# W1 turned by whole-batch PE transposes through a six-bank ring, and the block-diagonal matrices filled by masked multiplies instead of a cleared buffer

A Trainium2 kernel in raw Bass, reviewed for correctness before it was run.

## The reference

~~~python
import numpy as np
import jax
import jax.numpy as jnp
def _softmax(x, axis=-1):
    return jax.nn.softmax(x, axis=axis)
def _gelu(x):
    return jax.nn.gelu(x, approximate=True)
def _silu(x):
    return jax.nn.silu(x)
def _sigmoid(x):
    return jax.nn.sigmoid(x)
def _layernorm(x, axis=-1, eps=1e-05):
    m = jnp.mean(x, axis=axis, keepdims=True)
    v = jnp.var(x, axis=axis, keepdims=True)
    return (x - m) / jnp.sqrt(v + eps)
def _scatter_add(tgt, idx, src, axis=0):
    return tgt.at[idx].add(src)
def _segment_sum(src, seg, n):
    return jax.ops.segment_sum(src, seg, n)
kernel_name = 'mk_cond_resid_d2_seqx_r4_4a8c89'
def setup_inputs(seed: int=0):
    np.random.seed(seed)
    _w = jnp.asarray
    def _rec_inputs():
        import jax
        import jax.numpy as jnp
        _rk = jax.random.key(seed)
        x = -7.109e-05 + 0.9999 * jax.random.normal(jax.random.fold_in(_rk, 1), (128, 64, 512), jnp.float32)
        _lenS = 64 - jax.random.randint(jax.random.fold_in(_rk, 7), (128,), 0, max(1, 64 // 4) + 1, jnp.int32)
        _lenS2 = 64 - jax.random.randint(jax.random.fold_in(_rk, 8), (128,), 0, max(1, 64 // 4) + 1, jnp.int32)
        itok_B_0_7 = jax.random.randint(jax.random.fold_in(_rk, 11), (128,), 0, 8, jnp.int32)
        itok_B_1_198 = jax.random.randint(jax.random.fold_in(_rk, 12), (128,), 1, 199, jnp.int32)
        return (x, itok_B_0_7, itok_B_1_198)
    x, itok_B_0_7, itok_B_1_198 = _rec_inputs()
    def _L0_cond_setup():
        import jax, jax.numpy as jnp
        import numpy as np
        B, C, D, T, N_SUBJECTS = (128, 64, 64, 512, 8)
        key = jax.random.key(seed)
        kx, ks, kw = jax.random.split(key, 3)
        x = jax.random.normal(kx, (B, C, T), dtype=jnp.float32)
        subjects = jax.random.randint(ks, (B,), 0, N_SUBJECTS, dtype=jnp.int64)
        weights = jax.random.normal(kw, (N_SUBJECTS, C, D), dtype=jnp.float32) * (1.0 / C ** 0.5)
        return {'x': x, 'subjects': subjects, 'weights': weights}
    _L0_cond_all = _L0_cond_setup()
    _L0_cond_in = {k: v for k, v in _L0_cond_all.items() if k in ('weights',)}
    del _L0_cond_all
    def _L1_cond_setup():
        import jax, jax.numpy as jnp
        import numpy as np
        B, C, T = (128, 64, 512)
        S, D = (200, 64)
        key = jax.random.key(seed)
        k1, k2, k3 = jax.random.split(key, 3)
        x = jax.random.normal(k1, (B, C, T), dtype=jnp.float32)
        conditions = jax.random.randint(k2, (B,), 0, S, dtype=jnp.int64)
        weights = jax.random.normal(k3, (S, C, D), dtype=jnp.float32) / jnp.sqrt(jnp.float32(C))
        return {'x': x, 'conditions': conditions, 'weights': weights}
    _L1_cond_all = _L1_cond_setup()
    _L1_cond_in = {k: v for k, v in _L1_cond_all.items() if k in ('weights',)}
    del _L1_cond_all
    return {'x': x, 'itok_B_0_7': itok_B_0_7, 'itok_B_1_198': itok_B_1_198, 'L0_cond_weights': _L0_cond_in['weights'], 'L1_cond_weights': _L1_cond_in['weights']}
def reference(x, itok_B_0_7, itok_B_1_198, L0_cond_weights, L1_cond_weights):
    import jax
    import jax.numpy as jnp
    def _L0_cond_ref(x, subjects, weights):
        import jax, jax.numpy as jnp
        import numpy as np
        B, C, D, T, N_SUBJECTS = (128, 64, 64, 512, 8)
        w = weights[subjects]
        out = jnp.einsum('bct,bcd->bdt', x, w)
        return out
    def _L1_cond_ref(x, conditions, weights):
        import jax, jax.numpy as jnp
        import numpy as np
        B, C, T = (128, 64, 512)
        S, D = (200, 64)
        w = weights[conditions]
        return jnp.einsum('bct,bcd->bdt', x, w)
    x = x + _L0_cond_ref(x, itok_B_0_7, L0_cond_weights)
    x = x + _L1_cond_ref(x, itok_B_1_198, L1_cond_weights)
    return x
_drawn_inputs = setup_inputs
def setup_inputs(seed=0):
    import zlib
    import numpy as np
    out = dict(_drawn_inputs(seed))
    spreads = {}
    factors = {}
    for name, (base, spread) in spreads.items():
        noise = np.random.default_rng([zlib.crc32(name.encode()), seed]).standard_normal(out[name].shape)
        drawn = base * np.exp(spread * noise) if base else spread * noise
        out[name] = jnp.asarray(drawn.astype(out[name].dtype))
    for name, factor in factors.items():
        out[name] = (out[name] * factor).astype(out[name].dtype)
    return out
~~~

## The kernel before

This version passed the check below.

~~~python
import concourse.bass as bass
from concourse import mybir
from contextlib import ExitStack
def kernel_body(
    nc: bass.Bass,
    x_dram: bass.AP,
    subject_dram: bass.AP,
    cond_dram: bass.AP,
    w0_dram: bass.AP,
    w1_dram: bass.AP,
    out_dram: bass.AP,
):
    fp32 = mybir.dt.float32
    i32 = mybir.dt.int32
    ALU = mybir.AluOpType
    B, C, T = x_dram.shape
    S0 = w0_dram.shape[0]
    P = 2 * C
    J = 2
    Q = C // J
    SLOT = 4
    SLOTS = B // SLOT
    UNIT = 2 * SLOT
    UNITS = B // UNIT
    BANK = 512
    assert B == P and T == BANK and UNIT * C == BANK
    ROWS = S0 * C // P
    BLOCKS = [(0, 1), (1, 1), (2, 2), (4, 2), (6, 2), (8, 4), (12, 4)]
    M_COLUMNS = 4
    M_RING = 8
    M_BANK = 6
    Y_RING = 3
    TURN = 8
    TURNS = C // TURN
    W1_RING = 4
    EARLY = 2
    POOL = mybir.EngineType.Pool
    DVE = mybir.EngineType.DVE
    HALVES = [slice(0, C), slice(C, P)]
    QUARTERS = [slice(r * Q, (r + 1) * Q) for r in range(SLOT)]
    x_view = x_dram.rearrange("(s b) (p j) t -> (b p) s (j t)", b=SLOT, j=J)
    out_view = out_dram.rearrange("(s b) (q i) t -> (b q) s (i t)", b=SLOT, i=J)
    ctx = ExitStack()
    with ctx:
        def sb(name, shape, dt):
            return ctx.enter_context(nc.sbuf_tensor(name, shape, dt))
        def sem(name):
            return ctx.enter_context(nc.semaphore(name))
        xy = sb("xy", [P, SLOTS, J * T], fp32)
        w0_rows = sb("w0_rows", [P, ROWS, C], fp32)
        w0t = sb("w0t", [P, S0 * C], fp32)
        w1_rows = sb("w1_rows", [B, C, C], fp32)
        w1 = sb("w1", [P, UNITS * SLOT, C], fp32)
        w0b = sb("w0b", [P, UNITS * SLOT, C], fp32)
        m_diag = sb("m_diag", [P, 2, M_RING, J, P], fp32)
        ident = sb("ident", [P, P], fp32)
        cond = sb("cond", [B, 1], i32)
        subjects = sb("subjects", [1, B], i32)
        psum = ctx.enter_context(nc.psum_tensor("psum", [P, 8, BANK], fp32))
        w0_psum = psum[0:C, 7, :]
        s_cond = sem("s_cond")
        s_subjects = sem("s_subjects")
        s_w0_rows = sem("s_w0_rows")
        s_gather = sem("s_gather")
        s_gather_sent = sem("s_gather_sent")
        s_m_clear = sem("s_m_clear")
        s_zeros = sem("s_zeros")
        s_ident = sem("s_ident")
        s_w0_turned = sem("s_w0_turned")
        s_w0t = sem("s_w0t")
        s_w1_plus = sem("s_w1_plus")
        s_w1_turned = sem("s_w1_turned")
        s_w1_v = sem("s_w1_v")
        s_w1_s = sem("s_w1_s")
        s_w0b = sem("s_w0b")
        s_w0b_early = sem("s_w0b_early")
        s_m_psum = sem("s_m_psum")
        s_m_v = sem("s_m_v")
        s_m_s = sem("s_m_s")
        s_y_psum = sem("s_y_psum")
        s_y_v = sem("s_y_v")
        s_y_s = sem("s_y_s")
        s_x = [sem(f"s_x{n}") for n in range(UNITS)]
        s_out = [sem(f"s_out{n}") for n in range(UNITS)]
        block = ctx.enter_context(nc.Block())
        @block.sync
        def _(sp):
            def load(s, n):
                sp.dma_start(xy[:, s:s + n, :], x_view[:, s:s + n, :]).then_inc(s_x[s // 2], 16)
            sp.dma_start(cond[:, :], cond_dram.rearrange("(b o) -> b o", o=1)).then_inc(s_cond, 16)
            load(0, 2)
            load(2, 1)
            sp.wait_ge(s_gather_sent, 1)
            load(3, 1)
            for v in range(2, UNITS):
                load(2 * v, 2)
            for v in range(UNITS):
                sp.wait_ge(s_y_v, 4 * (v + 1))
                sp.wait_ge(s_y_s, 4 * (v + 1))
                sp.dma_start(out_view[:, 2 * v:2 * v + 2, :], xy[:, 2 * v:2 * v + 2, :]).then_inc(s_out[v], 16)
            for v in range(UNITS):
                sp.wait_ge(s_out[v], 16)
        @block.gpsimd
        def _(pool):
            nc.gpsimd.memset(ident[:, :], 0.0).then_inc(s_zeros, 1)
            pool.wait_ge(s_zeros, 1)
            nc.gpsimd.affine_select(out=ident[:, :], in_=ident[:, :], compare_op=ALU.not_equal, fill=1.0,
                                    base=0, pattern=[[-1, P]], channel_multiplier=1).then_inc(s_ident, 1)
            pool.wait_ge(s_cond, 16)
            nc.gpsimd.indirect_dma_start(
                out=w1_rows[:, :, :].rearrange("b d e -> b (d e)"), out_offset=None,
                in_=w1_dram.rearrange("s d e -> s (d e)"),
                in_offset=bass.IndirectOffsetOnAxis(ap=cond[:, 0:1], axis=0),
                engine_sem=s_gather_sent).then_inc(s_gather, 16)
            pool.wait_ge(s_subjects, 16)
            for first in range(EARLY * UNIT, B, 2 * UNIT):
                _, picked = nc.values_load_multi_w_load_instructions(
                    subjects[0:1, first:first + 2 * UNIT], engines=(POOL,), min_val=0, max_val=S0 - 1,
                    skip_runtime_bounds_check_because="subjects index the 8 matrices")
                if first == EARLY * UNIT:
                    pool.wait_ge(s_gather, 16)
                    pool.wait_ge(s_w0t, 4)
                for n in range(2 * UNIT):
                    v, odd, r = (first + n) // UNIT, n // SLOT % 2, n % SLOT
                    nc.gpsimd.tensor_copy(w0b[HALVES[odd], v * SLOT + r, :],
                                          w0t[HALVES[odd], bass.ds(picked[n] * C, C)]).then_inc(s_w0b, 1)
        @block.tensor
        def _(pe):
            pe.wait_ge(s_ident, 1)
            pe.wait_ge(s_w0_rows, 16)
            for z in range(ROWS):
                last = nc.tensor.transpose(w0_psum[:, z * P:(z + 1) * P], w0_rows[:, z, :], ident[:, :])
            last.then_inc(s_w0_turned, 1)
            of = ident[:, :].rearrange("q (v o r) -> q o v r", o=2, r=SLOT)
            pe.wait_ge(s_w1_plus, 1)
            for n in range(TURNS):
                if n >= W1_RING:
                    before = n - W1_RING
                    pe.wait_ge((s_w1_v, s_w1_s)[before % 2], before // 2 + 1)
                for z in range(TURN):
                    for odd, rows in enumerate(HALVES):
                        last = nc.tensor.matmul(psum[rows, n % W1_RING, z * C:(z + 1) * C],
                                                w1_rows[:, :, n * TURN + z], of[:, odd, :, :],
                                                start=True, stop=True)
                last.then_inc(s_w1_turned, 1)
            def products(k):
                first, n = BLOCKS[k]
                if first + n <= EARLY:
                    pe.wait_ge(s_w0b_early, UNIT * (first + n))
                else:
                    pe.wait_ge(s_w0b, UNIT * (first + n - EARLY))
                if k >= 1:
                    pe.wait_ge(s_m_v, SLOT * k)
                    pe.wait_ge(s_m_s, SLOT * k)
                for v in range(first, first + n):
                    for j in range(J):
                        for r in range(SLOT):
                            for odd, rows in enumerate(HALVES):
                                at = (v % M_COLUMNS * J + j) * C
                                last = nc.tensor.matmul(psum[QUARTERS[r], M_BANK + odd, at:at + C],
                                                        w0b[rows, v * SLOT + r, j * Q:(j + 1) * Q],
                                                        w1[rows, v * SLOT + r, :], start=True, stop=True)
                last.then_inc(s_m_psum, 1)
            def apply(k):
                first, n = BLOCKS[k]
                pe.wait_ge(s_m_v, SLOT * (k + 1))
                pe.wait_ge(s_m_s, SLOT * (k + 1))
                for s in range(2 * first, 2 * (first + n)):
                    v, odd = s // 2, s % 2
                    pe.wait_ge(s_x[v], 32 if v == 1 else 16)
                    if s >= Y_RING:
                        pe.wait_ge(s_y_v, 2 * (s - Y_RING + 1))
                        pe.wait_ge(s_y_s, 2 * (s - Y_RING + 1))
                    for j in range(J):
                        for h, rows in enumerate(HALVES):
                            last = nc.tensor.matmul(psum[:, 2 * (s % Y_RING) + h, :],
                                                    m_diag[rows, odd, v % M_RING, j, :],
                                                    xy[rows, s, j * T:(j + 1) * T],
                                                    start=j == 0, stop=j == J - 1)
                    last.then_inc(s_y_psum, 1)
            pe.wait_ge(s_w1_v, TURNS // 2)
            pe.wait_ge(s_w1_s, TURNS // 2)
            products(0)
            for k in range(len(BLOCKS)):
                if k + 1 < len(BLOCKS):
                    products(k + 1)
                apply(k)
        def copy_w1(eng, copy, done, n):
            eng.wait_ge(s_w1_turned, n + 1)
            part = slice(n * TURN // J, (n + 1) * TURN // J)
            copy(w1[:, :, :].rearrange("q p (i e) -> q p i e", i=J)[:, :, :, part],
                 psum[:, n % W1_RING, :].rearrange("q (y i p) -> q p i y", i=J, p=UNITS * SLOT)).then_inc(done, 1)
        def copy_m(eng, copy, done, odd, k):
            first, n = BLOCKS[k]
            eng.wait_ge(s_m_psum, k + 1)
            if first + n > M_RING:
                eng.wait_ge(s_y_psum, 2 * (first + n - M_RING))
            at = first % M_COLUMNS * J * C
            for r, rows in enumerate(QUARTERS):
                to = m_diag[rows, odd, first % M_RING:first % M_RING + n, :, :].rearrange(
                    "q v j (i b e) -> q b (v j) i e", i=J, b=2)
                copy(to[:, r % 2, :, :, :],
                     psum[rows, M_BANK + odd, at:at + n * J * C].rearrange("q (w i e) -> q w i e", i=J, e=Q)
                     ).then_inc(done, 1)
        def copy_y(eng, copy, done, i, s):
            eng.wait_ge(s_y_psum, s + 1)
            for h, rows in enumerate(HALVES):
                copy(xy[rows, s, i * T:(i + 1) * T], psum[HALVES[i], 2 * (s % Y_RING) + h, :]).then_inc(done, 1)
        def copies(eng, copy, w1_done, m_done, y_done, odd):
            for n in range(odd, TURNS, 2):
                copy_w1(eng, copy, w1_done, n)
            eng.wait_ge(s_m_clear, 1)
            copy_m(eng, copy, m_done, odd, 0)
            copy_m(eng, copy, m_done, odd, 1)
            for k, (first, n) in enumerate(BLOCKS):
                for s in range(2 * first, 2 * (first + n)):
                    copy_y(eng, copy, y_done, odd, s)
                if k + 2 < len(BLOCKS):
                    copy_m(eng, copy, m_done, odd, k + 2)
        @block.vector
        def _(dve):
            dve.wait_ge(s_gather_sent, 1)
            nc.vector.memset(m_diag[:, :, :, :, :], 0.0).then_inc(s_m_clear, 1)
            dve.wait_ge(s_ident, 1)
            dve.wait_ge(s_subjects, 16)
            dve.wait_ge(s_w0_turned, 1)
            turned = w0_psum.rearrange("q (y j s k) -> q j s k y", y=J, j=J, s=S0)
            one = ident[0:C, 0:C].rearrange("q (o k y j) -> q j o k y", o=1, y=J, j=J)
            for rows in HALVES:
                for j in range(J):
                    nc.vector.tensor_tensor(
                        w0t[rows, :].rearrange("q (s j k y) -> q j s k y", s=S0, j=J, y=J)[:, j, :, :, :],
                        turned[:, j, :, :, :],
                        one[:, j, :, :, :].to_broadcast((C, S0, Q // J, J)), ALU.add).then_inc(s_w0t, 1)
            _, picked = nc.values_load_multi_w_load_instructions(
                subjects[0:1, 0:EARLY * UNIT], engines=(DVE,), min_val=0, max_val=S0 - 1,
                skip_runtime_bounds_check_because="subjects index the 8 matrices")
            dve.wait_ge(s_w0t, 4)
            for n in range(EARLY * UNIT):
                v, odd, r = n // UNIT, n // SLOT % 2, n % SLOT
                nc.vector.tensor_copy(w0b[HALVES[odd], v * SLOT + r, :],
                                      w0t[HALVES[odd], bass.ds(picked[n] * C, C)]).then_inc(s_w0b_early, 1)
            dve.wait_ge(s_gather, 16)
            diagonal = w1_rows[:, :, :].rearrange("b d e -> b (d e)")[:, ::C + 1]
            nc.vector.tensor_scalar_add(diagonal, diagonal, 1.0).then_inc(s_w1_plus, 1)
            copies(dve, nc.vector.tensor_copy, s_w1_v, s_m_v, s_y_v, 0)
        @block.scalar
        def _(act):
            act.dma_start(w0_rows[:, :, :], w0_dram.rearrange("s (k j) d -> (s k) j d", j=ROWS)
                          ).then_inc(s_w0_rows, 16)
            act.dma_start(subjects[:, :], subject_dram.rearrange("(o b) -> o b", o=1)).then_inc(s_subjects, 16)
            copies(act, nc.scalar.copy, s_w1_s, s_m_s, s_y_s, 1)
_INS = ['x', 'itok_B_0_7', 'itok_B_1_198', 'L0_cond_weights', 'L1_cond_weights']
_OUTS = [((128, 64, 512), 'float32')]
def kernel(**inputs):
    import numpy as _np
    import concourse.bacc as _bacc
    from concourse import mybir as _mybir
    from concourse.bass_utils import run_bass_kernel_spmd as _run
    nc = _bacc.Bacc("TRN2", target_bir_lowering=False, num_devices=1)
    arrays, args = {}, []
    for name in _INS:
        a = _np.ascontiguousarray(inputs[name])
        arrays[f"in_{name}_dram"] = a
        args.append(nc.dram_tensor(f"in_{name}_dram", a.shape, _mybir.dt.from_np(a.dtype), kind="ExternalInput").ap())
    for i, (shape, dtype) in enumerate(_OUTS):
        dt = _mybir.dt.from_np(_np.dtype(dtype))
        args.append(nc.dram_tensor(f"out_{i}_dram", shape, dt, kind="ExternalOutput").ap())
    kernel_body(nc, *args)
    r = _run(nc, [arrays], core_ids=[0])
    got = tuple(r.results[0][f"out_{i}_dram"] for i in range(len(_OUTS)))
    return got[0]
~~~

## The change

The kernel folds both residual layers into one matrix per batch, (I+W0)(I+W1), and applies it to x through block-diagonal stationary operands. This version turns W1 with full 128-column transposes, four columns of W1 per PSUM bank over six banks, and leaves the split of even and odd output channels to the later PSUM read. It drops the large `m_diag` memset: two full-height multiplies by a 0/1 per-partition mask write both the blocks and the zeros. That replaces four 32-partition copies per block and engine with two 128-partition instructions.

~~~diff
--- before.py
+++ after.py
@@ -29,11 +29,11 @@
     M_COLUMNS = 4
     M_RING = 8
     M_BANK = 6
     Y_RING = 3
-    TURN = 8
+    TURN = 4
     TURNS = C // TURN
-    W1_RING = 4
+    W1_RING = 6
     EARLY = 2
     POOL = mybir.EngineType.Pool
     DVE = mybir.EngineType.DVE
     HALVES = [slice(0, C), slice(C, P)]
@@ -53,8 +53,9 @@
         w1 = sb("w1", [P, UNITS * SLOT, C], fp32)
         w0b = sb("w0b", [P, UNITS * SLOT, C], fp32)
         m_diag = sb("m_diag", [P, 2, M_RING, J, P], fp32)
         ident = sb("ident", [P, P], fp32)
+        mask = sb("mask", [P, 2], fp32)
         cond = sb("cond", [B, 1], i32)
         subjects = sb("subjects", [1, B], i32)
         psum = ctx.enter_context(nc.psum_tensor("psum", [P, 8, BANK], fp32))
         w0_psum = psum[0:C, 7, :]
@@ -62,9 +63,9 @@
         s_subjects = sem("s_subjects")
         s_w0_rows = sem("s_w0_rows")
         s_gather = sem("s_gather")
         s_gather_sent = sem("s_gather_sent")
-        s_m_clear = sem("s_m_clear")
+        s_mask = sem("s_mask")
         s_zeros = sem("s_zeros")
         s_ident = sem("s_ident")
         s_w0_turned = sem("s_w0_turned")
         s_w0t = sem("s_w0t")
@@ -105,8 +106,13 @@
             nc.gpsimd.memset(ident[:, :], 0.0).then_inc(s_zeros, 1)
             pool.wait_ge(s_zeros, 1)
             nc.gpsimd.affine_select(out=ident[:, :], in_=ident[:, :], compare_op=ALU.not_equal, fill=1.0,
                                     base=0, pattern=[[-1, P]], channel_multiplier=1).then_inc(s_ident, 1)
+            nc.gpsimd.memset(mask[:, :], 0.0).then_inc(s_zeros, 1)
+            pool.wait_ge(s_zeros, 2)
+            for r, rows in enumerate(QUARTERS):
+                nc.gpsimd.memset(mask[rows, r % 2:r % 2 + 1], 1.0).then_inc(s_mask, 1)
+            pool.wait_ge(s_mask, SLOT)
             pool.wait_ge(s_cond, 16)
             nc.gpsimd.indirect_dma_start(
                 out=w1_rows[:, :, :].rearrange("b d e -> b (d e)"), out_offset=None,
                 in_=w1_dram.rearrange("s d e -> s (d e)"),
@@ -130,29 +136,26 @@
             pe.wait_ge(s_w0_rows, 16)
             for z in range(ROWS):
                 last = nc.tensor.transpose(w0_psum[:, z * P:(z + 1) * P], w0_rows[:, z, :], ident[:, :])
             last.then_inc(s_w0_turned, 1)
-            of = ident[:, :].rearrange("q (v o r) -> q o v r", o=2, r=SLOT)
             pe.wait_ge(s_w1_plus, 1)
             for n in range(TURNS):
                 if n >= W1_RING:
                     before = n - W1_RING
-                    pe.wait_ge((s_w1_v, s_w1_s)[before % 2], before // 2 + 1)
+                    pe.wait_ge((s_w1_v, s_w1_s)[before % 2], 2 * (before // 2 + 1))
                 for z in range(TURN):
-                    for odd, rows in enumerate(HALVES):
-                        last = nc.tensor.matmul(psum[rows, n % W1_RING, z * C:(z + 1) * C],
-                                                w1_rows[:, :, n * TURN + z], of[:, odd, :, :],
-                                                start=True, stop=True)
+                    last = nc.tensor.transpose(psum[0:C, n % W1_RING, z * B:(z + 1) * B],
+                                               w1_rows[:, :, n * TURN + z], ident[:, :])
                 last.then_inc(s_w1_turned, 1)
             def products(k):
                 first, n = BLOCKS[k]
                 if first + n <= EARLY:
                     pe.wait_ge(s_w0b_early, UNIT * (first + n))
                 else:
                     pe.wait_ge(s_w0b, UNIT * (first + n - EARLY))
                 if k >= 1:
-                    pe.wait_ge(s_m_v, SLOT * k)
-                    pe.wait_ge(s_m_s, SLOT * k)
+                    pe.wait_ge(s_m_v, 2 * k)
+                    pe.wait_ge(s_m_s, 2 * k)
                 for v in range(first, first + n):
                     for j in range(J):
                         for r in range(SLOT):
                             for odd, rows in enumerate(HALVES):
@@ -162,10 +165,10 @@
                                                         w1[rows, v * SLOT + r, :], start=True, stop=True)
                 last.then_inc(s_m_psum, 1)
             def apply(k):
                 first, n = BLOCKS[k]
-                pe.wait_ge(s_m_v, SLOT * (k + 1))
-                pe.wait_ge(s_m_s, SLOT * (k + 1))
+                pe.wait_ge(s_m_v, 2 * (k + 1))
+                pe.wait_ge(s_m_s, 2 * (k + 1))
                 for s in range(2 * first, 2 * (first + n)):
                     v, odd = s // 2, s % 2
                     pe.wait_ge(s_x[v], 32 if v == 1 else 16)
                     if s >= Y_RING:
@@ -177,51 +180,50 @@
                                                     m_diag[rows, odd, v % M_RING, j, :],
                                                     xy[rows, s, j * T:(j + 1) * T],
                                                     start=j == 0, stop=j == J - 1)
                     last.then_inc(s_y_psum, 1)
-            pe.wait_ge(s_w1_v, TURNS // 2)
-            pe.wait_ge(s_w1_s, TURNS // 2)
+            pe.wait_ge(s_w1_v, TURNS)
+            pe.wait_ge(s_w1_s, TURNS)
             products(0)
             for k in range(len(BLOCKS)):
                 if k + 1 < len(BLOCKS):
                     products(k + 1)
                 apply(k)
         def copy_w1(eng, copy, done, n):
             eng.wait_ge(s_w1_turned, n + 1)
-            part = slice(n * TURN // J, (n + 1) * TURN // J)
-            copy(w1[:, :, :].rearrange("q p (i e) -> q p i e", i=J)[:, :, :, part],
-                 psum[:, n % W1_RING, :].rearrange("q (y i p) -> q p i y", i=J, p=UNITS * SLOT)).then_inc(done, 1)
-        def copy_m(eng, copy, done, odd, k):
+            turned = psum[0:C, n % W1_RING, :].rearrange("q (k v o r) -> q o v r k", k=TURN, o=2, r=SLOT)
+            for odd, rows in enumerate(HALVES):
+                copy(w1[rows, :, n * TURN:(n + 1) * TURN].rearrange("q (v r) k -> q v r k", r=SLOT),
+                     turned[:, odd, :, :, :]).then_inc(done, 1)
+        def copy_m(eng, scale, done, odd, k):
             first, n = BLOCKS[k]
             eng.wait_ge(s_m_psum, k + 1)
             if first + n > M_RING:
                 eng.wait_ge(s_y_psum, 2 * (first + n - M_RING))
             at = first % M_COLUMNS * J * C
-            for r, rows in enumerate(QUARTERS):
-                to = m_diag[rows, odd, first % M_RING:first % M_RING + n, :, :].rearrange(
-                    "q v j (i b e) -> q b (v j) i e", i=J, b=2)
-                copy(to[:, r % 2, :, :, :],
-                     psum[rows, M_BANK + odd, at:at + n * J * C].rearrange("q (w i e) -> q w i e", i=J, e=Q)
-                     ).then_inc(done, 1)
+            to = m_diag[:, odd, first % M_RING:first % M_RING + n, :, :].rearrange(
+                "q v j (i b e) -> q b (v j) i e", i=J, b=2)
+            for b in range(2):
+                scale(to[:, b, :, :, :],
+                      psum[:, M_BANK + odd, at:at + n * J * C].rearrange("q (w e i) -> q w i e", i=J, e=Q),
+                      mask[:, b:b + 1]).then_inc(done, 1)
         def copy_y(eng, copy, done, i, s):
             eng.wait_ge(s_y_psum, s + 1)
             for h, rows in enumerate(HALVES):
                 copy(xy[rows, s, i * T:(i + 1) * T], psum[HALVES[i], 2 * (s % Y_RING) + h, :]).then_inc(done, 1)
-        def copies(eng, copy, w1_done, m_done, y_done, odd):
+        def copies(eng, copy, scale, w1_done, m_done, y_done, odd):
             for n in range(odd, TURNS, 2):
                 copy_w1(eng, copy, w1_done, n)
-            eng.wait_ge(s_m_clear, 1)
-            copy_m(eng, copy, m_done, odd, 0)
-            copy_m(eng, copy, m_done, odd, 1)
+            eng.wait_ge(s_mask, SLOT)
+            copy_m(eng, scale, m_done, odd, 0)
+            copy_m(eng, scale, m_done, odd, 1)
             for k, (first, n) in enumerate(BLOCKS):
                 for s in range(2 * first, 2 * (first + n)):
                     copy_y(eng, copy, y_done, odd, s)
                 if k + 2 < len(BLOCKS):
-                    copy_m(eng, copy, m_done, odd, k + 2)
+                    copy_m(eng, scale, m_done, odd, k + 2)
         @block.vector
         def _(dve):
-            dve.wait_ge(s_gather_sent, 1)
-            nc.vector.memset(m_diag[:, :, :, :, :], 0.0).then_inc(s_m_clear, 1)
             dve.wait_ge(s_ident, 1)
             dve.wait_ge(s_subjects, 16)
             dve.wait_ge(s_w0_turned, 1)
             turned = w0_psum.rearrange("q (y j s k) -> q j s k y", y=J, j=J, s=S0)
@@ -242,15 +244,15 @@
                                       w0t[HALVES[odd], bass.ds(picked[n] * C, C)]).then_inc(s_w0b_early, 1)
             dve.wait_ge(s_gather, 16)
             diagonal = w1_rows[:, :, :].rearrange("b d e -> b (d e)")[:, ::C + 1]
             nc.vector.tensor_scalar_add(diagonal, diagonal, 1.0).then_inc(s_w1_plus, 1)
-            copies(dve, nc.vector.tensor_copy, s_w1_v, s_m_v, s_y_v, 0)
+            copies(dve, nc.vector.tensor_copy, nc.vector.tensor_scalar_mul, s_w1_v, s_m_v, s_y_v, 0)
         @block.scalar
         def _(act):
             act.dma_start(w0_rows[:, :, :], w0_dram.rearrange("s (k j) d -> (s k) j d", j=ROWS)
                           ).then_inc(s_w0_rows, 16)
             act.dma_start(subjects[:, :], subject_dram.rearrange("(o b) -> o b", o=1)).then_inc(s_subjects, 16)
-            copies(act, nc.scalar.copy, s_w1_s, s_m_s, s_y_s, 1)
+            copies(act, nc.scalar.copy, nc.scalar.mul, s_w1_s, s_m_s, s_y_s, 1)
 _INS = ['x', 'itok_B_0_7', 'itok_B_1_198', 'L0_cond_weights', 'L1_cond_weights']
 _OUTS = [((128, 64, 512), 'float32')]
 def kernel(**inputs):
     import numpy as _np
~~~

## The check

The check is the build for the chip, then a run in the instruction-level simulator with its race detector on. The run must end, and the outputs must be finite and agree with the reference within bounds. The ways it can end:

A. it passes
B. a data race: two accesses to the same memory (SBUF, PSUM or DRAM) that nothing orders, a PSUM bank conflict among them
C. a semaphore race: a wait that different increments can meet, or an increment or clear that is not ordered with a wait and can change what the wait sees
D. deadlock or hang: instructions wait on each other for ever, whether the build finds the cycle, the simulator stops, or the run times out
E. NaN or inf turns up in an output or on the way
F. wrong values: finite, but they differ from the reference by more than the check allows
G. a read of memory that was never written or still holds another tile's data, or an access out of bounds
H. the build refuses the kernel: no space, an operand or instruction that the hardware rules do not allow, or a check of the builder such as low-precision accumulation
I. the chip stops the program with an error

## The review, before the run

**W1 layout.** The transpose writes `psum[0:C, n % W1_RING, z * B:(z + 1) * B]`, so PSUM row d, column z*128+b holds W1[b, d, 4n+z]. Four times 128 fp32 fills exactly one bank. `copy_w1` splits this as `(k v o r)` with k=4, v=16, o=2, r=4, and b = 8v+4o+r agrees with the batch order used for `w0b`. The two copies read partitions 0..63 and write partitions 0..63 and 64..127; `copy_y` already crosses halves this way. Both sides have shape [64,16,4,4], three free dimensions. Over n = 0..15 all 64 columns of `w1` are written, now in natural order e.

**M layout.** `products` now leaves e in natural order. `copy_m` compensates by reading `"q (w e i) -> q w i e"`, where e_nat = 2e+i. The earlier version split at the `w1` copy and read `(w i e)`. The split therefore happens exactly once in each version. Destination column i*64+b*32+e is the one `copy_y` expects.

**Zeros in `m_diag`.** The two values of b, with i and e, cover all 128 columns on all 128 partitions for each (v, j) of a block, so no byte depends on the removed memset. Mask quarter r has its one in column r%2, which is the old `to[:, r % 2]`. The source PSUM range is written for all four quarters by `products`, so zero multiplies finite, written data.

**Mask.** Pool writes zeros, waits `s_zeros` at 2, then issues four memsets on disjoint quarters, each adding one to `s_mask`. Vector and Scalar both execute `eng.wait_ge(s_mask, SLOT)` before the first multiply. The earlier `s_zeros` wait at 1 can be met only by the first memset, because Pool issues the second one later.

**W1 ring counts.** `copy_w1` now adds 2 per turn. Each engine takes 8 of the 16 turns, giving 16, and PE waits for `TURNS` = 16. On reuse, turn n-6 is number before//2 of engine before%2, and the wait is 2*(before//2+1). At n=6 that is `s_w1_v` at 2; at n=15, before=9, it is `s_w1_s` at 10. Both are exact.

**PSUM banks.** The W1 ring now takes banks 0..5, the same banks as the Y ring. No Y matmul is issued until both W1 counts reach 16. Bank 7 is read by Vector as `w0_psum`. Vector waits for `s_w0t` at 4 before any W1 copy, so `products(0)` comes after those reads. Each `start=True` transpose clears bits rather than data, as the Trainium skill's PSUM page says, so four transposes can share one bank.

**M counts.** `copy_m` adds 2 per block. `products(k)` waits for 2k and `apply(k)` for 2(k+1), on both engines. `products(1)` needs only `copy_m` of block 0, which does not wait for block 1, so no cycle appears. Ring reuse still waits on `s_y_psum`: 8 for block 5 and 16 for block 6.

**Interleaved writes.** The b=0 and b=1 multiplies write disjoint column runs with no wait between them. The `w0t` writes for j=0 and j=1 already have this form in the version that passed. Vector and Scalar also wrote interleaved parts of `w1` before.

**Removed wait.** Vector no longer waits for `s_gather_sent`. That wait guarded no data; the diagonal add still waits for `s_gather`, and Sync still uses the semaphore.

**Space and numerics.** SBUF is about 196 KiB per partition plus 8 bytes for the mask. The semaphore count is unchanged. The transposes and the 0/1 multiplies do not change the fp32 values that are kept.

**Least trusted place.** `nc.scalar.mul` receives `mask[:, b:b + 1]`, a per-partition operand, where a constant is the usual argument. The Trainium skill's ScalarE page allows a [128,1] pointer scale on an ACTIVATE, so the builder should accept it. The pattern has three free dimensions, as earlier copies did.

A 88%, B 3%, C 1%, D 1%, E 0.5%, F 2%, G 0.5%, H 3.5%, I 0.5%

Forecast: A

## The result

The version passed the check.

## An earlier try

An earlier version of this change failed with a data race:

~~~text
RaceCondition: Serialization hazard (Pool instruction with Q7 core 0 writing SBUF partitions 32-47 then Pool instruction with Q7 core 2 writing SBUF partitions 32-47): the earlier instruction is Pool instruction #10 and engine Pool is only synchronized with Pool instructions through #8 when the current instruction issues; two Q7 cores both reading, or both writing, the same 16 SBUF partitions at the same time can corrupt data and hang the Pool engine (seen on trn2 hardware). Make the Pool engine wait for the earlier instruction's completion before it issues the current one.
Earlier instruction:
I-145 :  PL Memset out=[dt.float32@mask_set+65:[[2, 32], [1, 1]]] mode=Const constant=1065353216  update:S[s_mask]++1
Current instruction:
I-188 :  PL TensorCopy out=[dt.float32@w0b_set+512:[[4096, 64], [1, 64]]] in=[dt.float32@w0t_set:R[Pool_tmp_193][[512, 64], [1, 64]]]  update:S[s_w0b]++1
~~~

From that version to this one:

~~~diff
--- before.py
+++ after.py
@@ -30,9 +30,9 @@
     M_RING = 8
     M_BANK = 6
     Y_RING = 3
-    TURN = 8
+    TURN = 4
     TURNS = C // TURN
-    W1_RING = 3
+    W1_RING = 6
     EARLY = 2
     POOL = mybir.EngineType.Pool
     DVE = mybir.EngineType.DVE
@@ -111,6 +111,7 @@
             pool.wait_ge(s_zeros, 2)
             for r, rows in enumerate(QUARTERS):
                 nc.gpsimd.memset(mask[rows, r % 2:r % 2 + 1], 1.0).then_inc(s_mask, 1)
+            pool.wait_ge(s_mask, SLOT)
             pool.wait_ge(s_cond, 16)
             nc.gpsimd.indirect_dma_start(
                 out=w1_rows[:, :, :].rearrange("b d e -> b (d e)"), out_offset=None,
@@ -139,11 +140,10 @@
             pe.wait_ge(s_w1_plus, 1)
             for n in range(TURNS):
                 if n >= W1_RING:
-                    pe.wait_ge(s_w1_v, J * (n - W1_RING + 1))
-                    pe.wait_ge(s_w1_s, J * (n - W1_RING + 1))
+                    before = n - W1_RING
+                    pe.wait_ge((s_w1_v, s_w1_s)[before % 2], 2 * (before // 2 + 1))
                 for z in range(TURN):
-                    bank = 2 * (n % W1_RING) + z // 4
-                    last = nc.tensor.transpose(psum[0:C, bank, (z % 4) * B:(z % 4 + 1) * B],
+                    last = nc.tensor.transpose(psum[0:C, n % W1_RING, z * B:(z + 1) * B],
                                                w1_rows[:, :, n * TURN + z], ident[:, :])
                 last.then_inc(s_w1_turned, 1)
             def products(k):
@@ -181,21 +181,19 @@
                                                     xy[rows, s, j * T:(j + 1) * T],
                                                     start=j == 0, stop=j == J - 1)
                     last.then_inc(s_y_psum, 1)
-            pe.wait_ge(s_w1_v, J * TURNS)
-            pe.wait_ge(s_w1_s, J * TURNS)
+            pe.wait_ge(s_w1_v, TURNS)
+            pe.wait_ge(s_w1_s, TURNS)
             products(0)
             for k in range(len(BLOCKS)):
                 if k + 1 < len(BLOCKS):
                     products(k + 1)
                 apply(k)
-        def copy_w1(eng, copy, done, odd, n):
+        def copy_w1(eng, copy, done, n):
             eng.wait_ge(s_w1_turned, n + 1)
-            bank = 2 * (n % W1_RING)
-            part = slice(n * TURN // J, (n + 1) * TURN // J)
-            turned = psum[0:C, bank:bank + 2, :].rearrange("q y (z i v o r) -> q o i v r (y z)", z=2, i=J, o=2, r=SLOT)
-            to = w1[HALVES[odd], :, :].rearrange("q (v r) (i e) -> q i v r e", r=SLOT, i=J)
-            for i in range(J):
-                copy(to[:, i, :, :, part], turned[:, odd, i, :, :, :]).then_inc(done, 1)
+            turned = psum[0:C, n % W1_RING, :].rearrange("q (k v o r) -> q o v r k", k=TURN, o=2, r=SLOT)
+            for odd, rows in enumerate(HALVES):
+                copy(w1[rows, :, n * TURN:(n + 1) * TURN].rearrange("q (v r) k -> q v r k", r=SLOT),
+                     turned[:, odd, :, :, :]).then_inc(done, 1)
         def copy_m(eng, scale, done, odd, k):
             first, n = BLOCKS[k]
             eng.wait_ge(s_m_psum, k + 1)
@@ -206,15 +204,15 @@
                 "q v j (i b e) -> q b (v j) i e", i=J, b=2)
             for b in range(2):
                 scale(to[:, b, :, :, :],
-                      psum[:, M_BANK + odd, at:at + n * J * C].rearrange("q (w i e) -> q w i e", i=J, e=Q),
+                      psum[:, M_BANK + odd, at:at + n * J * C].rearrange("q (w e i) -> q w i e", i=J, e=Q),
                       mask[:, b:b + 1]).then_inc(done, 1)
         def copy_y(eng, copy, done, i, s):
             eng.wait_ge(s_y_psum, s + 1)
             for h, rows in enumerate(HALVES):
                 copy(xy[rows, s, i * T:(i + 1) * T], psum[HALVES[i], 2 * (s % Y_RING) + h, :]).then_inc(done, 1)
         def copies(eng, copy, scale, w1_done, m_done, y_done, odd):
-            for n in range(TURNS):
-                copy_w1(eng, copy, w1_done, odd, n)
+            for n in range(odd, TURNS, 2):
+                copy_w1(eng, copy, w1_done, n)
             eng.wait_ge(s_mask, SLOT)
             copy_m(eng, scale, m_done, odd, 0)
             copy_m(eng, scale, m_done, odd, 1)
~~~

## Which parts matter

Each of these was run through the same check:

- the change without its part at lines 166 to 193 (from `pe.wait_ge(s_m_v, SLOT * (k + 1))`) of the kernel before: was refused by the build ("AssertionError: tensor_copy free size mismatch: AP[0] has 256 elements per partition, AP[1] has 512 elements per partition /   line 223, in kernel_body: @block.vector /   line 247, in _: copies(dve, nc.vector.tensor_copy, nc.vector.tensor_scalar_mul, s_w1_v, s_m_v, s_y_v, 0)")

## Why

**The mask on Pool.** An earlier try of this change failed here. Its race names a Pool Memset with output `mask_set+65:[[2, 32]`. At two elements per row, offset 65 is partition 32, column 1, which is the `QUARTERS[1]` memset. The other party is a later Pool TensorCopy into `w0b_set`.

The message has Q7 core 0 writing partitions 32-47 for the memset that starts at partition 32. It has core 2 writing them for the copy that starts at partition 0. The two instructions touch different buffers. The hazard is two cores on the same 16 partitions.

That try had the four `s_mask` increments but no Pool wait on them. `pool.wait_ge(s_w0t, 4)` could not stand in for one, because Vector makes those increments before its own wait on `s_mask`.

This version adds `pool.wait_ge(s_mask, SLOT)` straight after the four memsets. The count of 4 needs all four, so every quarter memset is complete before any of Pool's `w0b` copies. The full-height mask memset is covered by `pool.wait_ge(s_zeros, 2)`.

**The W1 ring.** Each turn fills one bank, and one engine reads it: Vector on even turns, Scalar on odd turns. Six is even, so in these turns Vector reads banks 0, 2, 4 and Scalar banks 1, 3, 5.

`copy_w1` adds two per turn, and PE waits with `2 * (before // 2 + 1)`. At n=6 that is `s_w1_v` at 2, so both half copies of turn 0 are done. Keeping the old `before // 2 + 1` would let PE overwrite bank 0 after one of the two copies (not run). Each engine has 8 turns, so 16 equals `TURNS`. The old `TURNS // 2`, now 8, would let `products(0)` start before all of `w1` is copied (not run).

The earlier try had both engines copy from the same two banks in every turn. The race detector reported the Pool hazard, so no run shows whether that arrangement would also have been refused.

**Shape of the W1 copy.** The run without the part at lines 166 to 193 was refused at 256 against 512 elements. With `TURN = 4` the old `part` is 2 wide, so its target holds 64·2·2 = 256 elements against a bank of 512. This shows that the old `copy_w1` cannot stay with the new turn size. It says nothing of the waits in the same part, because the build stopped first.

**Channel order.** `w1` now holds e in natural order, and `copy_m` reads `(w e i)`, which moves the even/odd split there. The earlier try split in `copy_w1` and read `(w i e)`. Splitting in both places or in neither would give wrong values (not run).

**The removed memset.** For each (v, j) of a block, the two `scale` instructions write all 128 columns on all partitions. `products` writes the source columns on all four quarters. No stale byte of `m_diag` reaches a matmul.

**M counts.** Two increments per block meet waits of `2 * k` and `2 * (k + 1)`. Because `products(k)` waits for the copies of block k-1, PE is never writing bank 6 or 7 while `copy_m` reads either.

**Not settled.** The full diff between the two versions changes the ring, the layout and the Pool wait together. That the wait cured the reported race follows from the message and the code, not from a run that changed only that line.

## On a chip

The pass shows values and ordering in the simulator, not speed: with Vector's wait on `s_gather_sent` gone, its fp32 `w0b` copies from SBUF to SBUF may now hold up Pool while it writes the gather's descriptors, which would be a delay and not a wrong value. The tool message says the Q7 hazard was seen on trn2 hardware, but no chip run of this version is shown.

## The review in hindsight

The forecast was right. It was carried by the counts ("At n=6 that is `s_w1_v` at 2; at n=15, before=9, it is `s_w1_s` at 10"), by the coverage of `m_diag`, and by the single even/odd split.

There is one real gap. The mask paragraph follows `s_mask` only to its readers: "Vector and Scalar both execute `eng.wait_ge(s_mask, SLOT)`". It never mentions Pool's own `pool.wait_ge(s_mask, SLOT)`, which orders the quarter memsets before the `w0b` copies on the same engine. The earlier try lacked that wait and failed on exactly this pair.

The code pointed to it. Pool never reads `mask`, so a Pool wait on `s_mask` needs a reason. The reason is that Pool instructions with different start partitions follow one another. The Trainium skill's GPSIMD page says that consecutive Pool instructions are no barrier between cores. Its fixed map of core k to partitions 16k to 16k+15 would not predict core 0 on partitions 32-47, though; only the tool message shows that.

The place named least trusted, `nc.scalar.mul` with a mask column, was accepted by the build and gave values within bounds.

## What to carry to other kernels

When a change adds Pool instructions on part of the partitions, check them against every earlier and later Pool instruction with another partition start, even when the two touch different buffers. A wait on their semaphore by the reading engines does not by itself order Pool with itself; look for a wait on Pool that cannot be met before they complete. When a turn size or the number of copies per turn changes, redo the copy's shape and every wait count together: here the old copy with the new turn size was refused by the build.
